# Attention query and key staging: query arrivals counted per head parity, first key group split over two DMA queues, max tiles and value projection reordered

A Trainium2 kernel in raw Bass, reviewed for correctness before it was run.

## The reference

~~~python
import numpy as np
import jax
import jax.numpy as jnp
def _softmax(x, axis=-1):
    return jax.nn.softmax(x, axis=axis)
def _gelu(x):
    return jax.nn.gelu(x, approximate=True)
def _silu(x):
    return jax.nn.silu(x)
def _sigmoid(x):
    return jax.nn.sigmoid(x)
def _layernorm(x, axis=-1, eps=1e-05):
    m = jnp.mean(x, axis=axis, keepdims=True)
    v = jnp.var(x, axis=axis, keepdims=True)
    return (x - m) / jnp.sqrt(v + eps)
def _scatter_add(tgt, idx, src, axis=0):
    return tgt.at[idx].add(src)
def _segment_sum(src, seg, n):
    return jax.ops.segment_sum(src, seg, n)
kernel_name = 'mk_cond_seq_d4_seqx_r4_2cd273'
def setup_inputs(seed: int=0):
    np.random.seed(seed)
    _w = jnp.asarray
    def _rec_inputs():
        import jax
        import jax.numpy as jnp
        _rk = jax.random.key(seed)
        x = -0.000125 + 0.9999 * jax.random.normal(jax.random.fold_in(_rk, 1), (4, 512, 256), jnp.float32)
        _lenS = 512 - jax.random.randint(jax.random.fold_in(_rk, 7), (4,), 0, max(1, 512 // 4) + 1, jnp.int32)
        _lenS2 = 512 - jax.random.randint(jax.random.fold_in(_rk, 8), (4,), 0, max(1, 512 // 4) + 1, jnp.int32)
        cond_256 = 0.000887014 + 1.03683 * jax.random.normal(jax.random.fold_in(_rk, 11), (4, 64), jnp.float32)
        return (x, cond_256)
    x, cond_256 = _rec_inputs()
    def _L0_cond_setup():
        import jax, jax.numpy as jnp
        import numpy as np
        EPS = 1e-05
        key = jax.random.key(seed)
        k1, k2, k3, k4 = jax.random.split(key, 4)
        b, t, d, num_con = (8, 1024, 256, 64)
        return {'input': jax.random.normal(k1, (b, t, d), dtype=jnp.float32), 'convInfo': jax.random.normal(k2, (b, num_con), dtype=jnp.float32), 'weight': jnp.ones((d,), dtype=jnp.float32), 'bias': jnp.zeros((d,), dtype=jnp.float32), 'lin_w': jax.random.normal(k3, (d, num_con), dtype=jnp.float32) * (1.0 / np.sqrt(num_con)), 'lin_b': jax.random.normal(k4, (d,), dtype=jnp.float32) * 0.01}
    _L0_cond_all = _L0_cond_setup()
    _L0_cond_in = {k: v for k, v in _L0_cond_all.items() if k in ('weight', 'bias', 'lin_w', 'lin_b')}
    del _L0_cond_all
    def _L1_cond_setup():
        import jax, jax.numpy as jnp
        import numpy as np
        DIM = 256
        BN = 128
        H = 64
        DELTA_SCALE = 0.1
        key = jax.random.key(seed)
        ks = jax.random.split(key, 10)
        B, L = (16, 512)
        def init(k, shape, fan_in):
            bound = 1.0 / np.sqrt(fan_in)
            return jax.random.uniform(k, shape, jnp.float32, -bound, bound)
        return {'x': jax.random.normal(ks[0], (B, L, DIM), jnp.float32), 'h_lang': jax.random.normal(ks[1], (B, H), jnp.float32), 'Wd': init(ks[2], (BN, DIM), DIM), 'bd': init(ks[3], (BN,), DIM), 'Wu': init(ks[4], (DIM, BN), BN), 'bu': init(ks[5], (DIM,), BN), 'Wdd': init(ks[6], (BN * DIM, H), H), 'bdd': init(ks[7], (BN * DIM,), H), 'Wdu': init(ks[8], (DIM * BN, H), H), 'bdu': init(ks[9], (DIM * BN,), H)}
    _L1_cond_all = _L1_cond_setup()
    _L1_cond_in = {k: v for k, v in _L1_cond_all.items() if k in ('Wd', 'bd', 'Wu', 'bu', 'Wdd', 'bdd', 'Wdu', 'bdu')}
    del _L1_cond_all
    def _L2_cond_setup():
        import jax, jax.numpy as jnp
        import numpy as np
        EPS = 1e-06
        def act_quant(x):
            scale = 127.0 / jnp.clip(jnp.max(jnp.abs(x), axis=-1, keepdims=True), 1e-05, None)
            return jnp.clip(jnp.round(x * scale), -128.0, 127.0) / scale
        def weight_quant(w):
            scale = 1.0 / jnp.clip(jnp.mean(jnp.abs(w)), 1e-05, None)
            return jnp.clip(jnp.round(w * scale), -1.0, 1.0) / scale
        key = jax.random.key(seed)
        k0, k1, k2, k3, k4 = jax.random.split(key, 5)
        B, S, D, FF, C = (4, 1024, 256, 1024, 64)
        return {'x': jax.random.normal(k0, (B, S, D), jnp.float32), 'cond': jax.random.normal(k1, (B, C), jnp.float32), 'norm_w': jax.random.normal(k2, (D, C), jnp.float32) * 0.02, 'up_w': jax.random.normal(k3, (2 * FF, D), jnp.float32) * 0.02, 'down_w': jax.random.normal(k4, (D, FF), jnp.float32) * 0.02}
    _L2_cond_all = _L2_cond_setup()
    _L2_cond_in = {k: v for k, v in _L2_cond_all.items() if k in ('norm_w', 'up_w', 'down_w')}
    del _L2_cond_all
    def _L3_cond_setup():
        import jax, jax.numpy as jnp
        import numpy as np
        from math import sqrt
        D_MODEL = 256
        N_HEADS = 16
        D_T = 64
        D_HID = 4 * D_MODEL
        EPS = 1e-06
        def _rmsnorm(x):
            return x * jax.lax.rsqrt(jnp.mean(x * x, axis=-1, keepdims=True) + EPS)
        def _ada_rmsnorm(x, t, gamma_w, beta_w):
            gamma = (t @ gamma_w.T)[:, None, :]
            beta = (t @ beta_w.T)[:, None, :]
            return gamma * _rmsnorm(x) + beta
        def _attention(x, W_q, W_k, W_v, W_o):
            b, l, dm = x.shape
            d_head = dm // N_HEADS
            scale = sqrt(N_HEADS / dm)
            def split(y):
                return y.reshape(b, l, N_HEADS, d_head).transpose(0, 2, 1, 3)
            q = split(x @ W_q.T)
            k = split(x @ W_k.T)
            v = split(x @ W_v.T)
            attn = jax.nn.softmax(scale * jnp.einsum('bnqd,bnkd->bnqk', q, k), axis=-1)
            o = jnp.einsum('bnqk,bnkd->bnqd', attn, v)
            o = o.transpose(0, 2, 1, 3).reshape(b, l, dm)
            return o @ W_o.T
        def _swiglu(x, gate_w, hidden_w, out_w, out_b):
            return jax.nn.silu(x @ gate_w.T) * (x @ hidden_w.T) @ out_w.T + out_b
        key = jax.random.key(seed)
        ks = jax.random.split(key, 16)
        s = 0.02
        inp = {'x': jax.random.normal(ks[0], (4, 512, D_MODEL), dtype=jnp.float32), 't': jax.random.normal(ks[1], (4, D_T), dtype=jnp.float32), 'attn_gamma_w': jax.random.normal(ks[2], (D_MODEL, D_T), dtype=jnp.float32) * s, 'attn_beta_w': jax.random.normal(ks[3], (D_MODEL, D_T), dtype=jnp.float32) * s, 'W_q': jax.random.normal(ks[4], (D_MODEL, D_MODEL), dtype=jnp.float32) * s, 'W_k': jax.random.normal(ks[5], (D_MODEL, D_MODEL), dtype=jnp.float32) * s, 'W_v': jax.random.normal(ks[6], (D_MODEL, D_MODEL), dtype=jnp.float32) * s, 'W_o': jax.random.normal(ks[7], (D_MODEL, D_MODEL), dtype=jnp.float32) * s, 'attn_alpha_w': jax.random.normal(ks[8], (D_MODEL, D_T), dtype=jnp.float32) * s, 'ffn_gamma_w': jax.random.normal(ks[9], (D_MODEL, D_T), dtype=jnp.float32) * s, 'ffn_beta_w': jax.random.normal(ks[10], (D_MODEL, D_T), dtype=jnp.float32) * s, 'gate_w': jax.random.normal(ks[11], (D_HID, D_MODEL), dtype=jnp.float32) * s, 'hidden_w': jax.random.normal(ks[12], (D_HID, D_MODEL), dtype=jnp.float32) * s, 'out_w': jax.random.normal(ks[13], (D_MODEL, D_HID), dtype=jnp.float32) * s, 'out_b': jnp.zeros((D_MODEL,), dtype=jnp.float32), 'ffn_alpha_w': jax.random.normal(ks[14], (D_MODEL, D_T), dtype=jnp.float32) * s}
        return inp
    _L3_cond_all = _L3_cond_setup()
    _L3_cond_in = {k: v for k, v in _L3_cond_all.items() if k in ('attn_gamma_w', 'attn_beta_w', 'W_q', 'W_k', 'W_v', 'W_o', 'attn_alpha_w', 'ffn_gamma_w', 'ffn_beta_w', 'gate_w', 'hidden_w', 'out_w', 'out_b', 'ffn_alpha_w')}
    del _L3_cond_all
    return {'x': x, 'cond_256': cond_256, 'L0_cond_weight': _L0_cond_in['weight'], 'L0_cond_bias': _L0_cond_in['bias'], 'L0_cond_lin_w': _L0_cond_in['lin_w'], 'L0_cond_lin_b': _L0_cond_in['lin_b'], 'L1_cond_Wd': _L1_cond_in['Wd'], 'L1_cond_bd': _L1_cond_in['bd'], 'L1_cond_Wu': _L1_cond_in['Wu'], 'L1_cond_bu': _L1_cond_in['bu'], 'L1_cond_Wdd': _L1_cond_in['Wdd'], 'L1_cond_bdd': _L1_cond_in['bdd'], 'L1_cond_Wdu': _L1_cond_in['Wdu'], 'L1_cond_bdu': _L1_cond_in['bdu'], 'L2_cond_norm_w': _L2_cond_in['norm_w'], 'L2_cond_up_w': _L2_cond_in['up_w'], 'L2_cond_down_w': _L2_cond_in['down_w'], 'L3_cond_attn_gamma_w': _L3_cond_in['attn_gamma_w'], 'L3_cond_attn_beta_w': _L3_cond_in['attn_beta_w'], 'L3_cond_W_q': _L3_cond_in['W_q'], 'L3_cond_W_k': _L3_cond_in['W_k'], 'L3_cond_W_v': _L3_cond_in['W_v'], 'L3_cond_W_o': _L3_cond_in['W_o'], 'L3_cond_attn_alpha_w': _L3_cond_in['attn_alpha_w'], 'L3_cond_ffn_gamma_w': _L3_cond_in['ffn_gamma_w'], 'L3_cond_ffn_beta_w': _L3_cond_in['ffn_beta_w'], 'L3_cond_gate_w': _L3_cond_in['gate_w'], 'L3_cond_hidden_w': _L3_cond_in['hidden_w'], 'L3_cond_out_w': _L3_cond_in['out_w'], 'L3_cond_out_b': _L3_cond_in['out_b'], 'L3_cond_ffn_alpha_w': _L3_cond_in['ffn_alpha_w']}
def reference(x, cond_256, L0_cond_weight, L0_cond_bias, L0_cond_lin_w, L0_cond_lin_b, L1_cond_Wd, L1_cond_bd, L1_cond_Wu, L1_cond_bu, L1_cond_Wdd, L1_cond_bdd, L1_cond_Wdu, L1_cond_bdu, L2_cond_norm_w, L2_cond_up_w, L2_cond_down_w, L3_cond_attn_gamma_w, L3_cond_attn_beta_w, L3_cond_W_q, L3_cond_W_k, L3_cond_W_v, L3_cond_W_o, L3_cond_attn_alpha_w, L3_cond_ffn_gamma_w, L3_cond_ffn_beta_w, L3_cond_gate_w, L3_cond_hidden_w, L3_cond_out_w, L3_cond_out_b, L3_cond_ffn_alpha_w):
    import jax
    import jax.numpy as jnp
    def _L0_cond_ref(input, convInfo, weight, bias, lin_w, lin_b):
        import jax, jax.numpy as jnp
        import numpy as np
        EPS = 1e-05
        mean = jnp.mean(input, axis=-1, keepdims=True)
        var = jnp.mean(jnp.square(input - mean), axis=-1, keepdims=True)
        out = (input - mean) * jax.lax.rsqrt(var + EPS) * weight + bias
        tar_bias = jnp.tanh(convInfo @ lin_w.T + lin_b)[:, None, :]
        out = out + tar_bias
        return out * weight + bias
    def _L1_cond_ref(x, h_lang, Wd, bd, Wu, bu, Wdd, bdd, Wdu, bdu):
        import jax, jax.numpy as jnp
        import numpy as np
        DIM = 256
        BN = 128
        H = 64
        DELTA_SCALE = 0.1
        B, L, D = x.shape
        dWd = ((h_lang @ Wdd.T + bdd) * DELTA_SCALE).reshape(B, BN, D)
        dWu = ((h_lang @ Wdu.T + bdu) * DELTA_SCALE).reshape(B, D, BN)
        Wd_b = Wd + dWd
        Wu_b = Wu + dWu
        down = jax.nn.relu(jnp.einsum('bld,bnd->bln', x, Wd_b) + bd)
        up = jnp.einsum('bln,bdn->bld', down, Wu_b) + bu
        return x + up
    def _L2_cond_ref(x, cond, norm_w, up_w, down_w):
        import jax, jax.numpy as jnp
        import numpy as np
        EPS = 1e-06
        def act_quant(x):
            scale = 127.0 / jnp.clip(jnp.max(jnp.abs(x), axis=-1, keepdims=True), 1e-05, None)
            return jnp.clip(jnp.round(x * scale), -128.0, 127.0) / scale
        def weight_quant(w):
            scale = 1.0 / jnp.clip(jnp.mean(jnp.abs(w)), 1e-05, None)
            return jnp.clip(jnp.round(w * scale), -1.0, 1.0) / scale
        scale = cond @ norm_w.T + 1.0
        ms = jnp.mean(x * x, axis=-1, keepdims=True)
        h = x * (scale[:, None, :] * jax.lax.rsqrt(ms + EPS))
        u = h @ up_w.T
        val, gate = jnp.split(u, 2, axis=-1)
        h = val * jax.nn.gelu(gate, approximate=False)
        hq = h + jax.lax.stop_gradient(act_quant(h) - h)
        wq = down_w + jax.lax.stop_gradient(weight_quant(down_w) - down_w)
        y = hq @ wq.T
        return y + x
    def _L3_cond_ref(x, t, attn_gamma_w, attn_beta_w, W_q, W_k, W_v, W_o, attn_alpha_w, ffn_gamma_w, ffn_beta_w, gate_w, hidden_w, out_w, out_b, ffn_alpha_w):
        import jax, jax.numpy as jnp
        import numpy as np
        from math import sqrt
        D_MODEL = 256
        N_HEADS = 16
        D_T = 64
        D_HID = 4 * D_MODEL
        EPS = 1e-06
        def _rmsnorm(x):
            return x * jax.lax.rsqrt(jnp.mean(x * x, axis=-1, keepdims=True) + EPS)
        def _ada_rmsnorm(x, t, gamma_w, beta_w):
            gamma = (t @ gamma_w.T)[:, None, :]
            beta = (t @ beta_w.T)[:, None, :]
            return gamma * _rmsnorm(x) + beta
        def _attention(x, W_q, W_k, W_v, W_o):
            b, l, dm = x.shape
            d_head = dm // N_HEADS
            scale = sqrt(N_HEADS / dm)
            def split(y):
                return y.reshape(b, l, N_HEADS, d_head).transpose(0, 2, 1, 3)
            q = split(x @ W_q.T)
            k = split(x @ W_k.T)
            v = split(x @ W_v.T)
            attn = jax.nn.softmax(scale * jnp.einsum('bnqd,bnkd->bnqk', q, k), axis=-1)
            o = jnp.einsum('bnqk,bnkd->bnqd', attn, v)
            o = o.transpose(0, 2, 1, 3).reshape(b, l, dm)
            return o @ W_o.T
        def _swiglu(x, gate_w, hidden_w, out_w, out_b):
            return jax.nn.silu(x @ gate_w.T) * (x @ hidden_w.T) @ out_w.T + out_b
        a_alpha = (t @ attn_alpha_w.T)[:, None, :]
        x = x + a_alpha * _attention(_ada_rmsnorm(x, t, attn_gamma_w, attn_beta_w), W_q, W_k, W_v, W_o)
        f_alpha = (t @ ffn_alpha_w.T)[:, None, :]
        return x + f_alpha * _swiglu(_ada_rmsnorm(x, t, ffn_gamma_w, ffn_beta_w), gate_w, hidden_w, out_w, out_b)
    x = _L0_cond_ref(x, cond_256, L0_cond_weight, L0_cond_bias, L0_cond_lin_w, L0_cond_lin_b)
    x = _L1_cond_ref(x, cond_256, L1_cond_Wd, L1_cond_bd, L1_cond_Wu, L1_cond_bu, L1_cond_Wdd, L1_cond_bdd, L1_cond_Wdu, L1_cond_bdu)
    x = _L2_cond_ref(x, cond_256, L2_cond_norm_w, L2_cond_up_w, L2_cond_down_w)
    x = _L3_cond_ref(x, cond_256, L3_cond_attn_gamma_w, L3_cond_attn_beta_w, L3_cond_W_q, L3_cond_W_k, L3_cond_W_v, L3_cond_W_o, L3_cond_attn_alpha_w, L3_cond_ffn_gamma_w, L3_cond_ffn_beta_w, L3_cond_gate_w, L3_cond_hidden_w, L3_cond_out_w, L3_cond_out_b, L3_cond_ffn_alpha_w)
    return x
_drawn_inputs = setup_inputs
def setup_inputs(seed=0):
    import zlib
    import numpy as np
    out = dict(_drawn_inputs(seed))
    spreads = {'L0_cond_weight': (1.0, 0.2), 'L0_cond_bias': (0.0, 0.1), 'L3_cond_out_b': (0.0, 0.8)}
    factors = {'L0_cond_lin_b': 8.0,
     'L1_cond_bd': 4.247,
     'L2_cond_norm_w': 8.0,
     'L2_cond_up_w': 3.888,
     'L2_cond_down_w': 3.892,
     'L3_cond_attn_gamma_w': 8.0,
     'L3_cond_attn_beta_w': 8.0,
     'L3_cond_W_q': 8.0,
     'L3_cond_W_k': 8.0,
     'L3_cond_W_v': 8.0,
     'L3_cond_W_o': 8.0,
     'L3_cond_attn_alpha_w': 8.0,
     'L3_cond_ffn_gamma_w': 8.0,
     'L3_cond_ffn_beta_w': 8.0,
     'L3_cond_gate_w': 8.0,
     'L3_cond_hidden_w': 8.0,
     'L3_cond_out_w': 8.0,
     'L3_cond_ffn_alpha_w': 7.026}
    for name, (base, spread) in spreads.items():
        noise = np.random.default_rng([zlib.crc32(name.encode()), seed]).standard_normal(out[name].shape)
        drawn = base * np.exp(spread * noise) if base else spread * noise
        out[name] = jnp.asarray(drawn.astype(out[name].dtype))
    for name, factor in factors.items():
        out[name] = (out[name] * factor).astype(out[name].dtype)
    return out
~~~

## The kernel before

This version passed the check below.

Parts that the change does not touch are left out, as marked.

~~~python
from contextlib import ExitStack
import concourse.bass as bass
from concourse import mybir
F32 = mybir.dt.float32
F32R = mybir.dt.float32r
BF16 = mybir.dt.bfloat16
ACT = mybir.ActivationFunctionType
ALU = mybir.AluOpType
AX = mybir.AxisListType
B, L, D = 4, 512, 256
P = 128
C = D // P
T = L // P
CND = 64
BN = 128
FF = 1024
FT = FF // P
HID = 1024
HT = HID // P
NH, DH = 16, 16
G = 4
NG = NH // G
VW = DH + 1
SCALE = 0.25
MAGIC = 12582912.0
HYP_SCALE = 0.1
KROWS = 3 * 32
SROWS = KROWS + 2
V_W, V_BIAS, V_LINB, V_BD, V_BU = 0, 2, 4, 6, 7
Q_B0, Q_S2, Q_GA, Q_BA, Q_GF, Q_BF = 0, 2, 4, 6, 8, 10
NQ = 12
HP = 8
HALF_PIECE = 256
PIECES = 3
STAGES = 4
SLOT = 2
HALF = L // 2
QK_BANK = (2, 3, 7, 4)
TURN_MAX = (9, 8, 8)
TURN_HEADS = 12
RING = 3
LEAD = 3
def build(nc, x, cond_t, cond_blk, vec_w, alpha_w, vecs, out_b, hyp_base, hyp_bias, hyp_w,
          up_w, down_w, qk_w, vo_w, gh_w, out_w, out):
    ctx = ExitStack()
    with ctx:
        def sb(name, shape, dt=F32):
            return ctx.enter_context(nc.sbuf_tensor(name, shape, dt))
        def sem(name):
            return ctx.enter_context(nc.semaphore(name))
        upw = [sb(f"upw_{p}", [P, C, 2 * FF], F32R) for p in ("hi", "lo")]
        qkw = [sb(f"qkw_{p}", [P, C, 2 * D], F32R) for p in ("hi", "lo")]
        vow = sb("vow", [P, C, 2 * D])
        ghw = [sb(f"ghw_{p}", [P, C, 2 * HID], F32R) for p in ("hi", "lo")]
        outw = [sb(f"outw_{p}", [P, HT, D], F32R) for p in ("hi", "lo")]
        downq = sb("downq", [P, FT, D], BF16)
        hypw = sb("hypw", [P, B, 2 * D])
        alphaw = sb("alphaw", [CND, 2 * D])
        wo_alpha = sb("wo_alpha", [P, C, D])
        ident = sb("ident", [P, P])
        ident16 = sb("ident16", [P, P], BF16)
        vec = sb("vec", [P, 9])
        w_sq = sb("w_sq", [P, C])
        prm_all = sb("prm_all", [P, B, NQ])
        prm = sb("prm", [P, NQ])
        condT = sb("condT", [CND, B])
        cond_bc = sb("cond_bc", [CND, P])
# ... lines 68 to 77 left out
        wstat = sb("wstat", [P, 4])
        mx = sb("mx", [P, 2, G * T])
        warm = sb("warm", [P, 1])
        rden = sb("rden", [P, T, G])
        mrow = [sb(f"mrow_{p}", [G * T, P], F32R) for p in ("hi", "lo")]
        act_both = sb("act", [P, 2 * C, L], F32R)
        act = [act_both[:, p * C:(p + 1) * C, :] for p in range(2)]
        split = sb("split", [P, 8, L], F32R)
        kst = [sb(f"kst{i}", [P, G // 2, L], F32R) for i in range(3)]
        qst = [sb(f"qst{i}", [P, G, L], F32R) for i in range(2)] + [act_both]
        inp = kst[0:2]
        vals = sb("vals", [P, T, NH, VW])
        arena = sb("arena", [P, 9216])
        dn_s = [split[:, 4 + p, :] for p in range(2)]
        hyp_s = [split[:, 6 + p, :] for p in range(2)]
        qk_s = [[split[:, 4 * p + n, :] for n in range(4)] for p in range(2)]
        hh_s = [[split[:, 2 * p + n, :] for n in range(2)] for p in range(2)]
        def keys_of(g):
            return kst[(g + 2) % 3]
        def cut(first_col, columns, **dims):
# ... lines 98 to 117 left out
        x4_tok = cut(6144, 1024, t=T, d=D)
        x3_tok = cut(7168, 1024, t=T, d=D)
        xn3 = cut(0, 1024, t=T, d=D)
        xn4 = cut(8192, 1024, t=T, d=D)
        oS = cut(8192, 1024, r=2, n=L)
        qT8 = cut(8192, 1024).bitcast(BF16).rearrange("p (r f n) -> p r f n", r=2, f=FT)
        oT = cut(6144, 1024, c=C, n=L)
        tmpz = cut(0, 1024, t=T, d=D)
        piece = cut(0, 3072, r=PIECES, g=4, n=HALF_PIECE)
        vecw_in = [x2T[0:CND, 0, :], x2T[0:CND, 1, :], vow[0:CND, 1, :]]
        down_in = hypw[:, :, :].rearrange("p b n -> p (b n)")
        bias_in = vow[:, 0, :]
        hy = cut(6144, 2048, h=2, s=2, n=512)
        stage = [cut(col, 512) for col in (3072, 3584, 8192, 8704)]
        late_stage = [cut(col, 512) for col in (2048, 2560, 6144, 6656)]
        ones = alpha_ob[:, 0:P]
        base = alpha
        hyp_out = nc.dram_tensor("hyp_out", (2, 8, HP * 4 * 512), F32, kind="Internal").ap()
        psum = ctx.enter_context(nc.psum_tensor("psum", [P, 8, 512], F32))
        bank = [psum[:, i, :] for i in range(8)]
        first_dn = bank[6]
        small_in, params_in, hblk_in, vow_in, stage_in, down_sem, piece_in, hyp_moved, x_in = (
            [sem("small_in"), sem("params_in"), sem("hblk_in"), sem("vow_in"), [sem(f"stage_in{i}") for i in range(STAGES)], sem("down_in_s"),
             [sem(f"piece_in{i}") for i in range(PIECES)], sem("hyp_moved"), sem("x_in")])
        hyp_stored = [sem("hyp_stored0"), sem("hyp_stored1")]
        keys_free = sem("keys_free")
        queries_in = [sem(f"queries_in{i}") for i in range(3)]
        keys_in = [sem(f"keys_in{i}") for i in range(3)]
        hblk_set = sem("hblk_set")
        act_zero, keys_ones = sem("act_zero"), sem("keys_ones")
        rows_in, out_done = sem("rows_in"), sem("out_done")
        pool_ready = sem("pool_ready")
        x_first, hyp_rest = sem("x_first_in"), sem("hyp_rest")
        d_woalpha = sem("dve_wo_alpha")
        d_held, d_whi = sem("dve_held"), sem("dve_whi")
        chain = sem("dve_chain")
        pchain = sem("pool_chain")
        e_half, e_piece = sem("pe_half"), sem("pe_piece")
        (e_prm, e_wsum, e_alpha, e_l0T, e_down, e_up, e_x2tok, e_vg, e_qT, e_y, e_n1T, e_qk, e_v,
         e_max, e_maxT, e_score, e_pvk, e_oT, e_onT, e_wo, e_n2T, e_gh, e_out) = [
            sem("pe_" + n) for n in ("prm wsum alpha l0T down up x2tok vg qT y n1T qk v max maxT score "
                                     "pvk oT onT wo n2T gh out").split()]
        (a_tanh, a_hyp, a_whi, a_sd0, a_x1, a_dn, a_h2, a_x2tok, a_ss2, a_sd2, a_gelu, a_round, a_qT, a_ss3,
         a_sd3, a_h3, a_qk, a_v, a_mrow, a_p, a_o, a_onT, a_ss4, a_sd4, a_h4, a_silu) = [
            sem("act_" + n) for n in ("tanh hyp whi sd0 x1 dn h2 x2tok ss2 sd2 gelu round qT ss3 sd3 h3 qk v "
                                      "mrow p o onT ss4 sd4 h4 silu").split()]
        (d_const, d_wabs, d_downq, d_wlo, d_prm, d_base, d_hyp, d_batch, d_mv, d_xn, d_x1, d_dn, d_x2, d_h2,
         d_rs2, d_h, d_scale, d_q, d_x3, d_xn3, d_h3, d_qk, d_max, d_mrow, d_on, d_onT, d_x4, d_xn4, d_h4,
         d_hh, d_outs, d_hyps, d_bn, d_rs0, d_alpha, d_am, d_amc, d_dq, d_rsn, d_rden, d_ob, d_ff) = [
            sem("dve_" + n) for n in ("const wabs downq wlo prm base hyp batch mv xn x1 dn x2 h2 rs2 h scale q "
                                      "x3 xn3 h3 qk max mrow on onT x4 xn4 h4 hh outs hyps bn rs0 alpha am amc dq rsn "
                                      "rden ob ff").split()]
        splits = []
        for src, dst, per in ((up_w, upw, 2 * FF), (qk_w, qkw, 2 * D), (gh_w, ghw, 2 * HID)):
            for c in range(C):
                for n in range(0, per, 512):
                    splits.append((src[:, c, n:n + 512], dst[0][:, c, n:n + 512], dst[1][:, c, n:n + 512]))
        LATE = 2 * C * FF // 512 + C
        for f in range(0, HT, 2):
            splits.append(tuple(w[:, f:f + 2, :] for w in (out_w, *outw)))
        NU = NG * G * T
        FIRST_MAX = G * T + LEAD
# ... lines 180 to 182 left out
        NSPLIT = len(splits)
        def staged(n):
            return (stage if n < LATE else late_stage)[n % STAGES]
        NPIECE = 2 * HP
        HYP_BANK = (1, 2, 7)
        AT_PARAMS, AT_STATS, AT_TURN, AT_WSUM, AT_DOWN = 1, 3, 4, 6, 12
        SMALL = 4
        block = ctx.enter_context(nc.Block())
        @block.sync
        def _(sp):
            def load(p):
                m, s, col = p // (2 * HP), p % (2 * HP) // 2, p % 2 * HALF_PIECE
                if p >= PIECES:
                    sp.wait_ge(e_piece, p - PIECES + 1)
                sp.dma_start(piece[:, p % PIECES, :, :],
                             hyp_w[m].rearrange("p (g s n) -> p g s n", g=4, s=HP)[:, :, s, col:col + HALF_PIECE]
                             ).then_inc(piece_in[p % PIECES], 16)
            def fetch(m):
                for hf in range(2):
                    sp.wait_ge(hyp_stored[hf], 16 * 4 * (m + 1) * HP // SLOT // 2)
                if m == 0:
                    sp.wait_ge(d_downq, 1)
                    for r in range(C):
                        sp.dma_start(hypw[:, :, r * BN:(r + 1) * BN],
                                     hyp_out[0, 4 * r:4 * r + 4, :].rearrange("b (p n) -> p b n", p=P)
                                     ).then_inc(hyp_moved, 16)
                else:
                    for first, last, moved in ((0, 1, hyp_moved), (1, B, hyp_rest)):
                        for r in range(2):
# ... lines 212 to 218 left out
            for i in range(3):
                sp.dma_start(vecw_in[i], vec_w[:, 512 * i:512 * i + 512]).then_inc(params_in, 16)
            for p in range(1, 2 * NPIECE):
                load(p)
                if p == 2:
                    sp.dma_start(x_tok[:, :, :], x[0:L, :].rearrange("(t p) d -> p t d", p=P)
                                 ).then_inc(x_first, 16)
                if p == 4:
                    sp.dma_start(alpha[:, :], hyp_base).then_inc(small_in, 16)
                    sp.dma_start(bias_in, hyp_bias).then_inc(small_in, 16)
                if p == 6:
                    sp.dma_start(down_in, down_w).then_inc(down_sem, 16)
                if p == 8:
                    sp.dma_start(alphaw[:, :], alpha_w).then_inc(small_in, 16)
                    sp.dma_start(outb[:, :], out_b.partition_broadcast(P)).then_inc(small_in, 16)
                if p == 2 * (AT_DOWN - 1):
                    fetch(0)
            fetch(1)
            sp.wait_ge(d_base, 1)
            sp.wait_ge(e_prm, 1)
            sp.dma_start(vow[:, :, :], vo_w).then_inc(vow_in, 16)
            def stack_q(b, g):
                if g >= 3:
                    sp.wait_ge(e_score, b * (NG * T * G) + T * G * (g - 2))
                if g == 2:
                    sp.wait_ge(act_zero, b + 1)
                for k, part in enumerate((0, 1, 0)):
                    for e in range(2):
                        src = split[32 * g + DH * e:32 * g + DH * e + DH, 4 * part:4 * part + 2, :]
                        dst = qst[g % 3][32 * k + DH * e:32 * k + DH * e + DH, e::2, :]
                        sp.dma_start(dst.bitcast(F32), src.bitcast(F32)).then_inc(queries_in[g % 3], 16)
            def maxima_rows(b, g):
                for k, ready in enumerate((a_mrow, d_mrow)):
                    sp.wait_ge(ready, b * NG + g + 1)
                    dst = qst[g % 3][KROWS + k:KROWS + k + 1, :, :].rearrange("p i (t n) -> p (i t) n", t=T)
                    sp.dma_start(dst.bitcast(F32), mrow[k][:, :].bitcast(F32)).then_inc(rows_in, 16)
            def batch(b, last):
                if not last:
                    sp.wait_ge(d_x3, b * T + T)
                    sp.dma_start(x_tok[:, :, :], x[bass.ds(b * L + L, L), :].rearrange("(t p) d -> p t d", p=P)
                                 ).then_inc(x_in, 16)
                sp.wait_ge(a_qk, b * 4 + 2)
                sp.wait_ge(d_qk, b * 4 + 2)
                for g in range(3):
                    stack_q(b, g)
                maxima_rows(b, 0)
                maxima_rows(b, 1)
                stack_q(b, 3)
                maxima_rows(b, 2)
                maxima_rows(b, 3)
                sp.wait_ge(d_outs, b * 2 + 2)
                sp.dma_start(out[bass.ds(b * L, L), :].rearrange("(t p) d -> p t d", p=P), x4_tok[:, :, :]
                             ).then_inc(out_done, 16)
            with sp.Fori(0, B - 1) as b:
                batch(b, False)
            batch(B - 1, True)
            sp.wait_ge(out_done, 16 * B + 16)
        POOL_READY = 6
        @block.gpsimd
        def _(pool):
            pool.memset(hblk[:, 8:32], 0.0).then_inc(hblk_set, 1)
            pool.memset(ident[:, :], 0.0).then_inc(pchain, 1)
            pool.memset(ident16[:, :], 0.0).then_inc(pchain, 1)
            pool.wait_ge(pchain, 2)
            for m in (ident, ident16):
                pool.affine_select(out=m[:, :], in_=m[:, :], compare_op=ALU.not_equal, fill=1.0, base=0,
                                   pattern=[[-1, P]], channel_multiplier=1).then_inc(pool_ready, 1)
            for i in range(2):
                pool.memset(qst[i][:, :, :].bitcast(F32), 0.0).then_inc(pool_ready, 1)
            pool.memset(kst[2][:, :, :].bitcast(F32), 1.0).then_inc(pool_ready, 1)
            pool.memset(vals[:, :, :, :], 1.0).then_inc(pool_ready, 1)
            def stack_k(b, g):
                if g >= 3:
                    pool.wait_ge(keys_ones, b * 2 + 2)
                    pool.wait_ge(e_score, b * (NG * T * G) + T * G * (g - 2))
                    pool.sem_inc(keys_free, 1)
                for k, part in enumerate((0, 0, 1)):
                    src = split[32 * g:32 * g + 32, 4 * part + 2:4 * part + 4, :]
                    pool.dma_start(keys_of(g)[32 * k:32 * k + 32, :, :].bitcast(F32), src.bitcast(F32)
                                   ).then_inc(keys_in[g % 3], 16)
            def load_stage(n):
                if n >= STAGES:
                    pool.wait_ge(d_wlo, n - STAGES + 1)
                src = splits[n][0]
                dst = staged(n)
                if len(src.shape) == 3:
                    dst = dst.rearrange("p (a b) -> p a b", b=src.shape[2])
                pool.dma_start(dst, src).then_inc(stage_in[n % STAGES], 16)
            for n in range(LATE):
                load_stage(n)
            for i in range(2):
                pool.wait_ge(hyp_stored[i], 16 * 4 * NPIECE // SLOT // 2)
            pool.wait_ge(e_piece, 2 * NPIECE)
            for n in range(LATE, NSPLIT):
                load_stage(n)
            pool.wait_ge(pool_ready, POOL_READY)
            with pool.Fori(0, B) as b:
                pool.wait_ge(e_vg, b * 8 + 1)
                pool.sem_inc(keys_free, 1)
                pool.memset(qst[2][:, :, :].bitcast(F32), 0.0).then_inc(act_zero, 1)
                pool.wait_ge(act_zero, b + 1)
                pool.wait_ge(a_qk, b * 4 + 4)
                pool.wait_ge(d_qk, b * 4 + 4)
                pool.sem_inc(keys_free, 1)
                stack_k(b, 0)
                stack_k(b, 1)
                for i in range(2):
                    pool.memset(kst[i][KROWS:SROWS, :, :].bitcast(F32), 1.0).then_inc(keys_ones, 1)
                stack_k(b, 2)
                stack_k(b, 3)
        @block.scalar
        def _(s):
            def tanh():
                s.wait_ge(e_prm, 1)
                for c in range(C):
                    s.activation(prm_all[:, :, Q_B0 + c], bank[0][:, 4 * c:4 * c + 4], ACT.Tanh,
                                 bias=vec[:, V_LINB + c:V_LINB + c + 1]).then_inc(a_tanh, 1)
            def store(h):
                m, k = h * SLOT // HP, h * SLOT % HP
                s.wait_ge(a_hyp, SLOT * (h + 1))
                for g in range(4):
                    col = (g * HP + k) * 512
                    s.dma_start(hyp_out[m, :, col:col + SLOT * 512],
                                hy[32 * g:32 * g + 8, h % 2, :, :].rearrange("p s n -> p (s n)")
                                ).then_inc(hyp_stored[h % 2], 16)
            def hyp(n):
                s.wait_ge(e_piece, 2 * (n + 1))
                h = n // SLOT
                if h >= 2:
                    s.wait_ge(hyp_stored[h % 2], 16 * 4 * (h // 2))
                s.activation(hy[:, h % 2, n % SLOT, :], bank[HYP_BANK[n % 3]], ACT.Copy,
# ... lines 350 to 352 left out
            def weights(n):
                s.wait_ge(stage_in[n % STAGES], 16 * (n // STAGES + 1))
                src = staged(n)
                dst = splits[n][1]
                if len(dst.shape) == 3:
                    src = src.rearrange("p (a b) -> p a b", b=dst.shape[2])
                s.activation(dst, src, ACT.Copy).then_inc(a_whi, 1)
            def affine(b, done, src, cols, col_s, col_b, hi, signal, full=fT):
                for k in range(2):
                    for c in range(C):
                        if k == 0 and done is not None:
                            s.wait_ge(done, b * C + c + 1)
                        scale = w_sq[:, c:c + 1] if col_s is None else prm[:, col_s + c:col_s + c + 1]
                        to = (hi if k == 0 else full)[:, c, cols]
                        s.activation(to, src(c), ACT.Identity, scale=scale,
                                     bias=prm[:, col_b + c:col_b + c + 1]).then_inc(signal, 1)
            def half_affine(b, h, done, bank_no, col_s, col_b, hi, signal):
                s.wait_ge(done, b * 2 + h + 1)
                affine(b, None, lambda c: bank[bank_no][:, HALF * c:HALF * c + HALF],
                       slice(HALF * h, HALF * h + HALF), col_s, col_b, hi, signal)
            def square(tiles, src, spare, ss, signal):
                for t in tiles:
                    s.activation(spare[:, t, :], src[:, t, :], ACT.Square,
                                 accum_out=stat[:, ss, t:t + 1]).then_inc(signal, 1)
            def root(tiles, ss, sd, rooted):
# ... lines 378 to 385 left out
            def front_bottleneck(f, full=dn_f):
                s.wait_ge(e_down, f + 1)
                for dst in (dn_s[0], full):
                    s.activation(dst, bank[4], ACT.Relu, bias=vec[:, V_BD:V_BD + 1]).then_inc(a_dn, 1)
            def front_h2(f):
                for c in range(C):
# ... lines 392 to 407 left out
            def batch(b, last, first=False):
# ... lines 409 to 447 left out
                for n in range(4):
                    s.wait_ge(e_qk, b * 4 + n + 1)
                    s.activation(qk_s[0][n], bank[QK_BANK[n]], ACT.Copy, scale=SCALE if n < 2 else 1.0
                                 ).then_inc(a_qk, 1)
                for h in range(2):
                    s.wait_ge(e_v, b * 2 + h + 1)
# ... lines 454 to 472 left out
                for g in range(NG):
                    for k in range(T * G):
# ... lines 475 to 477 left out
                        if i == 0 and g * T + kb >= 2:
                            s.wait_ge(e_pvk, b * (NG * T) + g * T + kb - 1)
                        s.activation(probs[:, kb % 2, i, :], bank[3 + n % RING], ACT.Exp).then_inc(a_p, 1)
                        if k == 3 and g >= 1:
                            heads_copy(g - 1)
# ... lines 483 to 533 left out
        def _(v):
# ... lines 535 to 547 left out
            def absolute_sum():
                v.wait_ge(down_sem, 16)
                v.tensor_reduce(wstat[:, 0:1], down_in, AX.X, ALU.add, apply_absolute_value=True).then_inc(d_wabs, 1)
            def ternary():
                v.wait_ge(e_wsum, 1)
# ... lines 553 to 569 left out
            def weights(n):
                v.wait_ge(a_whi, n + 1)
                src, (_, hi, lo) = staged(n), splits[n]
                if len(hi.shape) == 3:
                    src = src.rearrange("p (a b) -> p a b", b=hi.shape[2])
                v.tensor_tensor(lo, src, hi, ALU.subtract).then_inc(d_wlo, 1)
            def subtract(lo, full, hi, signal):
                v.tensor_tensor(lo, full, hi, ALU.subtract).then_inc(signal, 1)
# ... lines 578 to 581 left out
            def front_stats(f, first=None):
                if first is not None:
                    v.wait_ge(first, 16)
                else:
                    v.wait_ge(x_in, f * 16)
                for t in range(T):
                    v.bn_stats(bn[:, t, :], x_tok[:, t, :]).then_inc(d_bn, 1)
                v.wait_ge(d_bn, f * T + T)
                v.sem_inc(d_held, 1)
                for t in range(T):
                    ins = v.bn_aggr(mv[:, t, :], bn[:, t, :])
# ... lines 593 to 641 left out
            def batch(b, last, first=False):
# ... lines 643 to 665 left out
                for t in range(T):
# ... lines 667 to 681 left out
                    am, amc, sq, dq = [stat[:, k, t:t + 1] for k in (AM, AMC, SQ, DQ)]
                    v.tensor_reduce(am, hbuf[:, t % 2, :], AX.X, ALU.max, apply_absolute_value=True
                                    ).then_inc(d_am, 1)
                    v.wait_ge(d_am, b * T + t + 1)
# ... lines 686 to 688 left out
                    v.tensor_scalar(dq, amc, wstat[:, 1:2], None, ALU.mult).then_inc(d_dq, 1)
                    if t >= 2:
                        down_out(t - 2)
                def norm(k, h, src, xn, rooted, signal):
                    v.wait_ge(rooted, b * 2 + h + 1)
                    v.reciprocal(stat[:, RSN, 2 * h:2 * h + 2], stat[:, SDN, 2 * h:2 * h + 2]).then_inc(d_rsn, 1)
                    v.wait_ge(d_rsn, b * 4 + 2 * k + h + 1)
                    for t in (2 * h, 2 * h + 1):
                        v.tensor_scalar(xn[:, t, :], src[:, t, :], stat[:, RSN, t:t + 1], None,
                                        ALU.mult).then_inc(signal, 1)
                down_out(T - 2)
                quantised(T - 1)
                norm(0, 0, x3_tok, xn3, a_sd3, d_xn3)
                lo_parts(b * 2, a_h3, inp[0], inp[1], d_h3, slice(0, HALF))
                down_out(T - 1)
                norm(0, 1, x3_tok, xn3, a_sd3, d_xn3)
                lo_parts(b * 2 + 1, a_h3, inp[0], inp[1], d_h3, slice(HALF, L))
                for n in range(4):
                    v.wait_ge(a_qk, b * 4 + n + 1)
                    v.scalar_tensor_tensor(qk_s[1][n], bank[QK_BANK[n]], SCALE if n < 2 else 1.0,
                                           qk_s[0][n], ALU.mult, ALU.subtract).then_inc(d_qk, 1)
                def maxima(u):
                    g, k = u // (G * T), u % (G * T)
                    v.wait_ge(e_max, b * NU + u + 1)
                    if k == 0 and g >= 2:
                        v.wait_ge(e_maxT, b * NG + g - 1)
                    v.reduce_max(mx[:, g % 2, k:k + 1], bank[u % RING], AX.X).then_inc(d_max, 1)
                def maxima_lo(g):
                    v.wait_ge(a_mrow, b * NG + g + 1)
                    v.scalar_tensor_tensor(mrow[1][:, :], bank[7][0:G * T, 0:P], -1.0, mrow[0][:, :], ALU.mult,
                                           ALU.subtract).then_inc(d_mrow, 1)
                def heads_out(g):
                    o = bank[7].rearrange("p (t i w) -> p t i w", t=T, i=G)
                    v.wait_ge(e_oT, b * NG + g + 1)
                    v.reciprocal(rden[:, :, :], o[:, :, :, DH]).then_inc(d_rden, 1)
                    v.wait_ge(d_rden, b * NG + g + 1)
                    v.tensor_tensor(otok[:, :, G * DH * g:G * DH * (g + 1)].rearrange("p t (i w) -> p t i w", i=G),
                                    o[:, :, :, 0:DH], rden[:, :, :].unsqueeze(3).to_broadcast([P, T, G, DH]),
                                    ALU.mult).then_inc(d_on, 1)
                for u in range(FIRST_MAX):
                    maxima(u)
                    if u == G * T:
                        maxima_lo(0)
                u = FIRST_MAX
                for g in range(NG):
                    for k in range(T * G):
                        while u < max_tiles(g, k):
                            maxima(u)
                            u += 1
                        if g + 1 < NG and k == TURN_MAX[g] + 1:
                            maxima_lo(g + 1)
                        if k == TURN_HEADS and g >= 1:
                            heads_out(g - 1)
# ... lines 742 to 790 left out
                if not last:
                    front_rms(b + 1)
            v.sem_inc(out_done, 16)
            ns = 0
            for n in range(NPIECE):
# ... lines 796 to 827 left out
        def _(pe):
# ... lines 829 to 838 left out
            def hyp(n):
                if n >= 3:
                    pe.wait_ge(a_hyp, n - 2)
                for p in (2 * n, 2 * n + 1):
                    pe.wait_ge(piece_in[p % PIECES], 16 * (p // PIECES + 1))
                    col = p % 2 * HALF_PIECE
                    for g in range(4):
                        ins = pe.matmul(bank[HYP_BANK[n % 3]][32 * g:32 * g + 32, col:col + HALF_PIECE],
                                        hblk[:, :], piece[:, p % PIECES, g, :], start=True, stop=True,
                                        tile_position=(0, 32 * g))
                    ins.then_inc(e_piece, 1)
            def product(dst, lhs, rhs, chunks, start=True, stop=True, skip=False, lo_ready=None):
                terms = [(c, a, 0) for c in chunks for a in (0, 1)] + [(c, 0, 1) for c in chunks]
                for n, (c, a, z) in enumerate(terms):
                    if z == 1 and lo_ready is not None:
                        pe.wait_ge(*lo_ready)
                        lo_ready = None
                    ins = pe.matmul(dst, lhs(a, c), rhs(z, c), start=start and n == 0,
                                    stop=stop and n == len(terms) - 1, skip_group_check=skip)
                return ins
            def turn(b, ready, signal, banks, src):
                for c in range(C):
                    for t in range(T):
                        if c == 0:
                            pe.wait_ge(ready, b * T + t + 1)
                        ins = pe.transpose(banks[c][:, P * t:P * t + P], src[:, t, P * c:P * c + P], ident[:, :])
                    ins.then_inc(signal, 1)
            def turn_half(b, h, ready, signal, dst, src):
                for t in (2 * h, 2 * h + 1):
                    pe.wait_ge(ready, b * T + t + 1)
                    for c in range(C):
                        col = HALF * c + P * (t % 2)
                        ins = pe.transpose(dst[:, col:col + P], src[:, t, P * c:P * c + P], ident[:, :])
                ins.then_inc(signal, 1)
            def front_turn(f):
                turn(f, d_xn, e_l0T, (bank[4], bank[5]), x_tok)
            def front_down(f, first=False):
                pe.wait_ge(d_hyp, 1 if first else f + 2)
                pe.wait_ge(d_x1, f * C + C)
                product(bank[4], lambda a, c: hyp_s[a][:, c * BN:(c + 1) * BN], lambda a, c: inp[a][:, c, :],
# ... lines 879 to 893 left out
            def batch(b, last, first=False):
                pe.wait_ge(d_h2, b * C + C)
                def turn_q(t):
                    pe.wait_ge(d_q, b * T + t + 1)
                    if t == 0:
                        pe.wait_ge(a_x2tok, b * 2 + 2)
                    else:
                        pe.wait_ge(a_qT, b * T + t)
                    for f in range(FT):
# ... lines 903 to 913 left out
                for t in range(T):
                    for j in range(2):
# ... lines 916 to 918 left out
                        for k in range(2):
                            col = k * FF + 512 * j
                            ins = product(bank[2 * (n % 2) + k], lambda a, c: inp[a][:, c, P * t:P * t + P],
                                          lambda a, c: upw[a][:, c, col:col + 512], range(C))
                        ins.then_inc(e_vg, 1)
                        if j == 0 and t >= 2:
# ... lines 925 to 927 left out
                            pe.matmul(bank[7], cond_bc[:, :], alphaw[:, :], start=True, stop=True
                                      ).then_inc(e_alpha, 1)
                    if t >= 1:
                        turn_q(t - 1)
                down(T - 2)
                def project(h, n):
                    cols = slice(HALF * h, HALF * h + HALF)
                    product(bank[QK_BANK[n]][:, cols], lambda a, c: qkw[a][:, c, P * n:P * n + P],
                            lambda a, c: inp[a][:, c, cols], range(C),
                            lo_ready=(d_h3, b * 4 + 2 * h + 2) if n == 0 else None
                            ).then_inc(e_half if h == 0 else e_qk, 1)
                if first:
                    pe.wait_ge(vow_in, 16)
                def values(h):
                    for t in (2 * h, 2 * h + 1):
                        for c in range(C):
                            ins = pe.matmul(bank[5 + h][:, D * (t % 2):D * (t % 2) + D],
                                            fT[:, c, P * t:P * t + P], vow[:, c, 0:D],
                                            start=(c == 0), stop=(c == C - 1))
                    ins.then_inc(e_v, 1)
                turn_q(T - 1)
                turn_half(b, 0, d_xn3, e_n1T, bank[0], xn3)
                down(T - 1)
                pe.wait_ge(a_h3, b * 8 + 2)
                for n in range(3):
                    project(0, n)
                values(0)
                turn_half(b, 1, d_xn3, e_n1T, bank[1], xn3)
                project(0, 3)
                pe.wait_ge(a_h3, b * 8 + 6)
                for n in range(4):
                    project(1, n)
                values(1)
                def max_tile(u):
                    g, i, t = u // (G * T), u % (G * T) // T, u % T
                    if u % (G * T) == 0:
                        in_turn = 2 if g % 3 == 0 else 1
                        pe.wait_ge(queries_in[g % 3], b * (6 * 16 * in_turn) + 6 * 16 * (g // 3 + 1))
                        pe.wait_ge(keys_in[g % 3], b * (3 * 16 * in_turn) + 3 * 16 * (g // 3 + 1))
                    if u >= RING:
                        pe.wait_ge(d_max, b * NU + u - RING + 1)
                    pe.matmul(bank[u % RING], qst[g % 3][0:KROWS, i, P * t:P * t + P],
                              keys_of(g)[0:KROWS, i // 2, :], start=True, stop=True).then_inc(e_max, 1)
                def turn_max(g):
                    pe.wait_ge(d_max, b * NU + G * T * (g + 1))
                    if g == 0:
                        pe.wait_ge(a_v, b * 2 + 2)
                    if g >= 3:
                        pe.wait_ge(d_on, b * NG + g - 2)
                    pe.transpose(bank[7][0:G * T, 0:P], mx[:, g % 2, :], ident[:, :]).then_inc(e_maxT, 1)
                def score_tile(g, kb, i):
                    k = (g * T + kb) * G + i
                    if k >= RING:
                        pe.wait_ge(a_p, b * (NG * T * G) + k - RING + 1)
                    if kb == 0 and i == 0:
                        if g == 1:
                            pe.wait_ge(keys_ones, b * 2 + 2)
                        pe.wait_ge(rows_in, b * (NG * 32) + 32 * (g + 1))
                    pe.matmul(bank[3 + k % RING], keys_of(g)[0:SROWS, i // 2, P * kb:P * kb + P],
                              qst[g % 3][0:SROWS, i, :], start=True, stop=True).then_inc(e_score, 1)
                def weigh(g, kb):
                    pe.wait_ge(a_p, b * (NG * T * G) + (g * T + kb + 1) * G)
                    if kb == 0 and g >= 1:
                        pe.wait_ge(a_o, b * NG + g)
                    for i in range(G):
# ... lines 993 to 996 left out
                def turn_heads(g):
                    pe.wait_ge(a_o, b * NG + g + 1)
                    if g + 2 < NG:
                        pe.wait_ge(d_mrow, b * NG + g + 3)
                    else:
                        pe.wait_ge(d_on, b * NG + g)
                    for t in range(T):
# ... lines 1004 to 1062 left out
                for f in range(HT):
                    if f >= 2:
                        pe.wait_ge(d_hh, b * (3 * HT) + 3 * (f - 2) + 1)
                    for h in range(2) if f == 0 else (None,):
                        if h == 1:
                            pe.wait_ge(a_h4, b * 8 + 6)
                        cols = slice(0, L) if h is None else slice(HALF * h, HALF * h + HALF)
                        for k in range(2):
                            col = k * HID + P * f
                            ins = product(bank[2 * (f % 2) + k][:, cols], lambda a, c: ghw[a][:, c, col:col + P],
                                          lambda a, c: act[a][:, c, cols], range(C),
                                          lo_ready=(d_h4, b * 4 + 2 * h + 2) if f == 0 and k == 0 else None)
                    ins.then_inc(e_gh, 1)
                    if f >= 1:
# ... lines 1077 to 1107 left out
def kernel(**inputs):
# ... lines 1109 to 1146 left out
    args = [nc.dram_tensor(k, v.shape, mybir.dt.from_np(v.dtype), kind="ExternalInput").ap()
            for k, v in arrays.items()]
    args.append(nc.dram_tensor("out_x", (B * L, D), F32, kind="ExternalOutput").ap())
# ... lines 1150 to 1153 left out
~~~

## The change

The change shortens the wait between the query/key projections and the first row-maximum matmuls. The stacked queries of a group now signal even and odd heads on separate semaphores, and the max tiles visit heads in the order 0, 2, 1, 3, so the two even heads can start before the odd copies land. For group 0, Pool copies the two high key blocks as soon as ScalarE has written them, and the sync queue copies the low block once VectorE's residual is ready. The first half of the value projection moves behind the second transpose and the fourth query/key projection, so the next normalised half starts earlier.

~~~diff
--- before.py
+++ after.py
@@ -37,8 +37,9 @@
 HALF = L // 2
 QK_BANK = (2, 3, 7, 4)
 TURN_MAX = (9, 8, 8)
 TURN_HEADS = 12
+HEAD_ORDER = (0, 2, 1, 3)
 RING = 3
 LEAD = 3
 def build(nc, x, cond_t, cond_blk, vec_w, alpha_w, vecs, out_b, hyp_base, hyp_bias, hyp_w,
           up_w, down_w, qk_w, vo_w, gh_w, out_w, out):
@@ -140,9 +141,10 @@
             [sem("small_in"), sem("params_in"), sem("hblk_in"), sem("vow_in"), [sem(f"stage_in{i}") for i in range(STAGES)], sem("down_in_s"),
              [sem(f"piece_in{i}") for i in range(PIECES)], sem("hyp_moved"), sem("x_in")])
         hyp_stored = [sem("hyp_stored0"), sem("hyp_stored1")]
         keys_free = sem("keys_free")
-        queries_in = [sem(f"queries_in{i}") for i in range(3)]
+        queries_in = [[sem(f"{e}_queries_in{i}") for i in range(3)] for e in ("even", "odd")]
+        keys_lo_in = sem("keys_lo_in")
         keys_in = [sem(f"keys_in{i}") for i in range(3)]
         hblk_set = sem("hblk_set")
         act_zero, keys_ones = sem("act_zero"), sem("keys_ones")
         rows_in, out_done = sem("rows_in"), sem("out_done")
@@ -241,13 +243,18 @@
                 if g >= 3:
                     sp.wait_ge(e_score, b * (NG * T * G) + T * G * (g - 2))
                 if g == 2:
                     sp.wait_ge(act_zero, b + 1)
-                for k, part in enumerate((0, 1, 0)):
-                    for e in range(2):
+                for e in range(2):
+                    for k, part in enumerate((0, 1, 0)):
                         src = split[32 * g + DH * e:32 * g + DH * e + DH, 4 * part:4 * part + 2, :]
                         dst = qst[g % 3][32 * k + DH * e:32 * k + DH * e + DH, e::2, :]
-                        sp.dma_start(dst.bitcast(F32), src.bitcast(F32)).then_inc(queries_in[g % 3], 16)
+                        sp.dma_start(dst.bitcast(F32), src.bitcast(F32)).then_inc(queries_in[e][g % 3], 16)
+                    if g == 0 and e == 0:
+                        sp.wait_ge(a_qk, b * 4 + 4)
+                        sp.wait_ge(d_qk, b * 4 + 4)
+                        sp.dma_start(keys_of(0)[64:96, :, :].bitcast(F32), split[0:32, 6:8, :].bitcast(F32)
+                                     ).then_inc(keys_lo_in, 16)
             def maxima_rows(b, g):
                 for k, ready in enumerate((a_mrow, d_mrow)):
                     sp.wait_ge(ready, b * NG + g + 1)
                     dst = qst[g % 3][KROWS + k:KROWS + k + 1, :, :].rearrange("p i (t n) -> p (i t) n", t=T)
@@ -291,9 +298,9 @@
                 if g >= 3:
                     pool.wait_ge(keys_ones, b * 2 + 2)
                     pool.wait_ge(e_score, b * (NG * T * G) + T * G * (g - 2))
                     pool.sem_inc(keys_free, 1)
-                for k, part in enumerate((0, 0, 1)):
+                for k, part in enumerate((0, 0, 1) if g > 0 else (0, 0)):
                     src = split[32 * g:32 * g + 32, 4 * part + 2:4 * part + 4, :]
                     pool.dma_start(keys_of(g)[32 * k:32 * k + 32, :, :].bitcast(F32), src.bitcast(F32)
                                    ).then_inc(keys_in[g % 3], 16)
             def load_stage(n):
@@ -317,11 +324,12 @@
                 pool.sem_inc(keys_free, 1)
                 pool.memset(qst[2][:, :, :].bitcast(F32), 0.0).then_inc(act_zero, 1)
                 pool.wait_ge(act_zero, b + 1)
                 pool.wait_ge(a_qk, b * 4 + 4)
+                pool.sem_inc(keys_free, 1)
+                stack_k(b, 0)
                 pool.wait_ge(d_qk, b * 4 + 4)
                 pool.sem_inc(keys_free, 1)
-                stack_k(b, 0)
                 stack_k(b, 1)
                 for i in range(2):
                     pool.memset(kst[i][KROWS:SROWS, :, :].bitcast(F32), 1.0).then_inc(keys_ones, 1)
                 stack_k(b, 2)
@@ -711,9 +719,10 @@
                     g, k = u // (G * T), u % (G * T)
                     v.wait_ge(e_max, b * NU + u + 1)
                     if k == 0 and g >= 2:
                         v.wait_ge(e_maxT, b * NG + g - 1)
-                    v.reduce_max(mx[:, g % 2, k:k + 1], bank[u % RING], AX.X).then_inc(d_max, 1)
+                    col = HEAD_ORDER[k // T] * T + k % T
+                    v.reduce_max(mx[:, g % 2, col:col + 1], bank[u % RING], AX.X).then_inc(d_max, 1)
                 def maxima_lo(g):
                     v.wait_ge(a_mrow, b * NG + g + 1)
                     v.scalar_tensor_tensor(mrow[1][:, :], bank[7][0:G * T, 0:P], -1.0, mrow[0][:, :], ALU.mult,
                                            ALU.subtract).then_inc(d_mrow, 1)
@@ -950,21 +959,29 @@
                 down(T - 1)
                 pe.wait_ge(a_h3, b * 8 + 2)
                 for n in range(3):
                     project(0, n)
-                values(0)
                 turn_half(b, 1, d_xn3, e_n1T, bank[1], xn3)
                 project(0, 3)
+                values(0)
                 pe.wait_ge(a_h3, b * 8 + 6)
                 for n in range(4):
                     project(1, n)
                 values(1)
                 def max_tile(u):
-                    g, i, t = u // (G * T), u % (G * T) // T, u % T
-                    if u % (G * T) == 0:
-                        in_turn = 2 if g % 3 == 0 else 1
-                        pe.wait_ge(queries_in[g % 3], b * (6 * 16 * in_turn) + 6 * 16 * (g // 3 + 1))
-                        pe.wait_ge(keys_in[g % 3], b * (3 * 16 * in_turn) + 3 * 16 * (g // 3 + 1))
+                    g, k, t = u // (G * T), u % (G * T) // T, u % T
+                    i = HEAD_ORDER[k]
+                    in_turn = 2 if g % 3 == 0 else 1
+                    if t == 0 and k % 2 == 0:
+                        pe.wait_ge(queries_in[k // 2][g % 3], b * (3 * 16 * in_turn) + 3 * 16 * (g // 3 + 1))
+                    if t == 0 and k == 0:
+                        if g == 0:
+                            pe.wait_ge(keys_in[0], b * (5 * 16) + 2 * 16)
+                            pe.wait_ge(keys_lo_in, b * 16 + 16)
+                        elif g == 3:
+                            pe.wait_ge(keys_in[0], b * (5 * 16) + 5 * 16)
+                        else:
+                            pe.wait_ge(keys_in[g], b * (3 * 16) + 3 * 16)
                     if u >= RING:
                         pe.wait_ge(d_max, b * NU + u - RING + 1)
                     pe.matmul(bank[u % RING], qst[g % 3][0:KROWS, i, P * t:P * t + P],
                               keys_of(g)[0:KROWS, i // 2, :], start=True, stop=True).then_inc(e_max, 1)
~~~

## The check

The check is the build for the chip, then a run in the instruction-level simulator with its race detector on. The run must end, and the outputs must be finite and agree with the reference within bounds. The ways it can end:

A. it passes
B. a data race: two accesses to the same memory (SBUF, PSUM or DRAM) that nothing orders, a PSUM bank conflict among them
C. a semaphore race: a wait that different increments can meet, or an increment or clear that is not ordered with a wait and can change what the wait sees
D. deadlock or hang: instructions wait on each other for ever, whether the build finds the cycle, the simulator stops, or the run times out
E. NaN or inf turns up in an output or on the way
F. wrong values: finite, but they differ from the reference by more than the check allows
G. a read of memory that was never written or still holds another tile's data, or an access out of bounds
H. the build refuses the kernel: no space, an operand or instruction that the hardware rules do not allow, or a check of the builder such as low-precision accumulation
I. the chip stops the program with an error

## The review, before the run

**Query counts.** `stack_q` issues three DMAs per parity, so each call adds 48 to `queries_in[e][g % 3]`. Slot 0 serves g=0 and g=3, which is 96 per batch. PE waits for 96b+48 and 96b+96 there, and for 48b+48 on slots 1 and 2. The g=3 copies wait for 16 scores of group 0. PE issues those after both parity waits of group 0 (u=0 and u=8), so later increments cannot satisfy an earlier wait.

**Key counts.** `keys_in[0]` gets 2·16 from g=0 and 3·16 from g=3, which is 80 per batch. The waits are `b * (5 * 16) + 2 * 16` and `+ 5 * 16`. Slots 1 and 2 get 48 per batch against 48b+48. `keys_lo_in` gets 16 per batch against 16b+16. All match on every trip.

**Key contents.** `keys_of(0)` is `kst[2]`. Pool writes rows 0:64 from `split[0:32, 2:4]`, the high keys, after `a_qk` 4b+4. SP writes rows 64:96 from `split[0:32, 6:8]`, the low keys, after `a_qk` and `d_qk` 4b+4. This is the old (hi, hi, lo) stack.

**Reuse of `kst[2]`.** Batch b-1 group 3 reads it on PE before batch b's `e_qk`, and `a_qk` follows that. `stack_k(b,3)` waits on `e_score`, which PE reaches only after its `keys_lo_in` wait. On trip 0 SP's write follows Pool's memset of `kst[2]` only through a `pool_ready` wait in code not shown. SP's existing writes to the Pool-cleared `qst[0]` need the same kind of chain, and `vals` (the sixth increment) needs the full count.

**PSUM.** Max tiles use banks 0 to 2, and bank 2 is `QK_BANK[0]`, read by ScalarE and VectorE. Pool's high-key DMAs no longer imply `d_qk`, but PE also waits on `keys_lo_in`, issued after `d_qk` 4b+4, before u=0. No bank collision is opened.

**Parity reads.** Even heads read planes 0 and 2 of `qst` while odd DMAs may still write planes 1 and 3 (`e::2`). Bytes are disjoint; the odd rows in even planes hold the memset zeros. A detector using bounding ranges would flag head 2. However, `fetch(0)` already has two unordered DMAs with interleaved column strips into `hypw`, and that version passed. Exact footprints are likely.

**Max columns.** PE takes `i = HEAD_ORDER[k]`. VectorE stores at `HEAD_ORDER[k // T] * T + k % T`, which is i·T+t. All 16 columns are written before `turn_max`, and `maxima_rows` sees the old `(i t)` layout. The reuse guard at k=0 still precedes every write of its group.

**`values(0)` moved.** It reads `fT` columns 0:256. PE's `d_h3` wait in `project(0, 0)` covers the full-precision half, since the low part is computed from it. ScalarE may now write `fT` columns 256:512 at the same time, which are disjoint. `turn_half` and `project(0, 3)` use banks 1 and 4, not 5. `values(0)` has no wait of its own, so the PE work that now precedes it loses no wait. ScalarE consumes `e_v` only after its four q/k copies.

**Deadlock.** SP now waits for `a_qk` and `d_qk` 4b+4 inside `stack_q(b, 0)`. Both depend only on PE projections already issued, not on SP's later copies. Pool's order is otherwise unchanged.

**`split` reuse.** PE still waits for every copy before the end of group 3's max tiles, and the keys still at u=48. Later writers of `hyp_s`, `dn_s` and `hh_s` keep their chain.

**Other.** Four more semaphores bring the visible total to about 133. `keys_free` now rises by four per batch instead of three, and no visible wait reads it. Arithmetic is unchanged.

Least trusted: the even-head reads beside odd-plane DMAs, then any unseen wait on `keys_free` or `keys_in`.

A 86%, B 6%, C 2%, D 2%, E 0.5%, F 1.5%, G 0.5%, H 1%, I 0.5%.
Forecast: A.

## The result

The version passed the check.

## Why

The pass fits a change that moves waits without removing any order a reader needs. The visible lines give these orders.

**Slot 0 counts.** Group 0 and group 3 share slot 0. Each `stack_q` call gives 3·16 = 48 per parity, so PE asks for 96b+48 and then 96b+96. For keys, Pool gives 32 for group 0 and 48 for group 3, and the waits are `b * (5 * 16) + 2 * 16` and `b * (5 * 16) + 5 * 16`. Each target is the running total of every copy that can have been issued on that semaphore when the wait is met, so no mixture of partial completions can meet it. A 3·16 wait left in place for group 0 would have stopped PE: group 3's copies wait for `e_score`, which PE signals later.

**Early group 3 copies.** SP and Pool both hold them until `b * (NG * T * G) + T * G * (g - 2)`, which is sixteen scores into the batch. PE passes both parity waits of group 0, at u=0 and u=8, before any of those scores. The sixteen scores also come after the group 0 max tiles, so slot 0 is free when it is rewritten.

**Split key load.** `stack_k(b, 0)` now runs after `a_qk` alone, and `(0, 0, 1) if g > 0 else (0, 0)` limits it to the high planes `split[0:32, 2:4]`. The low planes go through SP after `sp.wait_ge(d_qk, b * 4 + 4)`. Had the tuple stayed `(0, 0, 1)`, Pool would have read `split[0:32, 6:8]` with nothing ordering it after VectorE. Only `kst[2]` is written early. `stack_k(b, 1)` keeps its `d_qk` wait.

**Bank 2.** It is `QK_BANK[0]` and also a max-tile bank. Its readers are done at `a_qk` and `d_qk` 4b+1, and SP waits for 4b+2 of both before any query copy, so PE's first `queries_in` wait carries that order in both versions. `pe.wait_ge(keys_lo_in, b * 16 + 16)` carries the rest of `d_qk`, up to 4b+4, which Pool's group 0 copies no longer imply. PE meets both waits at the first tile.

**Even tiles beside odd copies.** Heads 0 and 2 read planes 0 and 2, while the odd copies write planes 1 and 3 through `e::2`. The bytes are disjoint. The unwritten rows of the even planes keep their zeros from Pool's memsets. The detector raised nothing here.

**Head order.** PE uses `i = HEAD_ORDER[k]` and VectorE stores at `HEAD_ORDER[k // T] * T + k % T`, so `mx` keeps its (i, t) columns. Leaving column `k` would have given heads 1 and 2 each other's maxima. That shift cancels in the division by the denominator whose reciprocal is `rden`, so, apart from rounding, it would show where exponentials overflowed or underflowed (not run).

**`values(0)`.** It reads `fT` columns 0 to 255. The `lo_ready` wait in `project(0, 0)` comes earlier in PE's order, and the low part is computed from that full-precision half. Bank 5 later serves as a score bank, and `turn_max(0)` waits for `a_v` 2b+2.

**Not settled.** The order between Pool's first memset of `kst[2]` and SP's first low-key copy runs through lines left out. The pass shows it was accepted but not which line gives it. No run separates the parts of the change, and no timing is shown.

## On a chip

A skill page, the Trainium skill's PSUM page, says that two engines on one bank and quadrant at once raise an error and spoil data on the chip; the semaphore chains through the query copies and `keys_lo_in` guard bank 2 by the code, but no chip run is shown. Whether the earlier start saves time is also open, since nothing shown measures it.

## The review in hindsight

The forecast was right. The deciding step was to recount slot 0 with its two users, giving 96 per parity for queries and 80 for keys, and then to tie group 3's increments to `e_score` behind PE's own waits. The second was seeing that the `d_qk` 4b+4 order, dropped from Pool's group 0 copies, returns through `keys_lo_in` before the first max tile; for bank 2 itself, SP's wait for 4b+2 ahead of the query copies already gave the order.

Its least trusted place, even-head reads beside odd-plane copies, was handled with a real precedent: `fetch(0)` writes interleaved strips of `hypw` with two unordered DMAs. That precedent is DMA against DMA rather than DMA against PE, so it was support and not proof.

One sentence is loose. It says SP's new waits depend on "PE projections already issued", yet SP has waited only for 4b+2 at that point. The sound argument is that all the projections precede `max_tile` in PE's code and need none of the group 0 stacking copies.

## What to carry to other kernels

When a load is split over two queues, list every order the old single wait gave as a side effect, such as a PSUM bank being free, and find which new wait carries each one. Recount a shared semaphore per loop trip for every user of its slot, make each wait equal the running total through the last DMA it is for, and check that no later DMA can be issued on it while one of those may still be in flight; the Trainium skill's page "DMA: Bandwidth & Descriptors" states that an intermediate value does not tell which bytes have landed. When the visiting order of tiles changes, check that producer and consumer apply the same permutation.
